# A change to a kernel

A Trainium2 kernel in raw Bass. Each change is traced through the code before it is run; then its result is given, and at the end why.

## The inputs

From the reference program:

~~~python
kernel_name = 'mk_dlrm_tower_d1_rec_r8_8b07ad'
~~~

The reference program's inputs, by name, type and shape:

~~~text
dense_ctx: float32 [2048, 16]
ids: int32 [2048, 39]
tbl_0: float32 [12500, 16]
tbl_1: float32 [1250, 16]
tbl_2: float32 [125000, 16]
tbl_3: float32 [1000, 16]
tbl_4: float32 [125000, 16]
tbl_5: float32 [12500, 16]
tbl_6: float32 [12500, 16]
tbl_7: float32 [1250, 16]
tbl_8: float32 [1250, 16]
tbl_9: float32 [1000, 16]
tbl_10: float32 [1000, 16]
tbl_11: float32 [1000, 16]
tbl_12: float32 [1000, 16]
tbl_13: float32 [1250, 16]
tbl_14: float32 [1250, 16]
tbl_15: float32 [1000, 16]
tbl_16: float32 [125000, 16]
tbl_17: float32 [12500, 16]
tbl_18: float32 [1250, 16]
tbl_19: float32 [1250, 16]
tbl_20: float32 [12500, 16]
tbl_21: float32 [125000, 16]
tbl_22: float32 [125000, 16]
tbl_23: float32 [1000, 16]
tbl_24: float32 [1250, 16]
tbl_25: float32 [1000, 16]
tbl_26: float32 [1000, 16]
tbl_27: float32 [1000, 16]
tbl_28: float32 [1000, 16]
tbl_29: float32 [12500, 16]
tbl_30: float32 [12500, 16]
tbl_31: float32 [1000, 16]
tbl_32: float32 [1000, 16]
tbl_33: float32 [12500, 16]
tbl_34: float32 [125000, 16]
tbl_35: float32 [125000, 16]
tbl_36: float32 [1250, 16]
tbl_37: float32 [1000, 16]
tbl_38: float32 [125000, 16]
W_top1: float32 [272, 512]
b_top1: float32 [512]
W_top2: float32 [512, 256]
b_top2: float32 [256]
W_top3: float32 [256, 1]
L0_rec_w0: float32 [39, 39, 128]
L0_rec_w1: float32 [39, 64, 128]
L0_rec_w2: float32 [39, 64, 128]
L0_rec_b0: float32 [128]
L0_rec_b1: float32 [128]
L0_rec_b2: float32 [128]
~~~

## The kernel

This version passes the check below.

~~~python
import concourse.bass as bass
from concourse import mybir
from contextlib import ExitStack
F32 = mybir.dt.float32
I32 = mybir.dt.int32
F32R = mybir.dt.float32r
ALU = mybir.AluOpType
ACT = mybir.ActivationFunctionType
AXIS = mybir.AxisListType
B, F, D, P = 2048, 39, 16, 128
S = 128
HALF = S // 2
GROUPS = B // P
CHUNKS = 4
CB = P // CHUNKS
N = CB * D
DIAG = 3
T0 = 7
R0 = DIAG * F
R0_LAST = 2 * F
TX = 20
WRAP = 20
COLS = B * D
QUAD = 4
RING = 4
SL0, SLX = -(-T0 // QUAD), TX // QUAD
SLC = SL0 + 2 * SLX
FIRST_TILE = (0, 4, 16, 8, 12)
SPLITS0 = [(0, 0, 2)]
SPLITSX = [(1, 0, 2), (2, 0, 2), (2, 3, 1), (3, 0, 2)]
EARLY = 3
SPLITS_C = len(SPLITS0) + 2 * len(SPLITSX)
PAIR_RING = 2
assert GROUPS and CHUNKS * sum(n == 2 for _, _, n in SPLITS0 + 2 * SPLITSX) % PAIR_RING == 0
SPLIT_TILES = [FIRST_TILE[k] + at + i for k, at, n in SPLITSX for i in range(n) if n == 2]
PLAIN_TILES = [t for t in range(TX - 1) if t not in SPLIT_TILES]
W_SPLITS = len(SPLIT_TILES) + 1
W_ORDER = (1, 2, 0)
X0_DIAG_DMAS, X0_PAIRS_DMAS, ST_DMAS = 2 * DIAG, 3, 4
RAW_DMAS, WEIGHT_DMAS, TOP_DMAS = 4, 8, 6
H1, H2, DENSE = 512, 256, 16
NB = 512
def top_order():
    steps = []
    for n in range(B // NB + 1):
        if n < B // NB:
            steps += [("h1", n, m) for m in range(H1 // P)]
        if n > 0:
            steps += [("h2", n - 1, m) for m in range(H2 // P)] + [("y", n - 1, 0)]
    return steps
TOP_ORDER = top_order()
TOP_STEPS = len(TOP_ORDER)
def last_h1(n):
    return TOP_ORDER.index(("h1", n, H1 // P - 1)) + 1
def build(nc, tables, ids, dense_t, w0f, w0s, w1, w2, b0, b1, b2, wt1, bt1, wt2, bt2, wt3, out):
    xt = nc.dram_tensor("x0_transposed", [F + WRAP, COLS], F32, kind="Internal").ap()
    ctx = ExitStack()
    with ctx:
        def sb(name, shape, dt=F32):
            return ctx.enter_context(nc.sbuf_tensor(name, shape, dt))
        def ps(name):
            return ctx.enter_context(nc.psum_tensor(name, [P, N], F32))
        def sem(name):
            return ctx.enter_context(nc.semaphore(name))
        x0_pairs = [sb(f"x0_pairs{i}", [P, TX, N]) for i in range(2)]
        x0_diag = sb("x0_diag", [P, T0 + 1, N])
        prod = sb("prod", [P, RING, QUAD, N])
        pair_hi = sb("pair_hi", [P, PAIR_RING, 2, N], F32R)
        pair_lo = sb("pair_lo", [P, PAIR_RING, 2, N], F32R)
        half_parts = sb("half_parts", [P, N], F32R)
        xk1 = sb("xk1", [P, N])
        xk2 = sb("xk2", [P, N])
        logit01 = sb("logit01", [P, CB + B])
        logit2 = sb("logit2", [P, CB + B])
        idx = sb("idx", [P, F], I32)
        emb = sb("emb", [P, F * D])
        stage = sb("stage", [P, CHUNKS, D // 2, CB])
        ident = sb("ident", [P, P])
        w0_sb = sb("w0_sb", [P, T0, S])
        w_plain = [sb(f"w{n}_plain", [P, len(PLAIN_TILES), S]) for n in (1, 2)]
        splits = [2, W_SPLITS, W_SPLITS]
        w_hi = [sb(f"w{n}_hi", [P, splits[n], S], F32R) for n in range(3)]
        w_lo = [sb(f"w{n}_lo", [P, splits[n], S], F32R) for n in range(3)]
        wt3_sb = sb("wt3_sb", [P, H2 // P])
        b0_sb = sb("b0_sb", [P, 1])
        b1_sb = sb("b1_sb", [P, 1])
        b2_sb = sb("b2_sb", [P, 1])
        bt1_sb = sb("bt1_sb", [P, H1 // P])
        bt2_sb = sb("bt2_sb", [P, H2 // P])
        w0_swapped = x0_pairs[1][0:R0, 0:2, :].rearrange("p a n -> p (a n)")[:, 0:T0 * S]
        w_raw = [x0_pairs[1][:, 2 + 2 * i:4 + 2 * i, :].rearrange("p a n -> p (a n)")[:, 0:W_SPLITS * S]
                 for i in range(2)]
        w_raw.insert(0, w0_sb[0:R0, 0:2, :].rearrange("p t s -> p (t s)"))
        def top_part(first, n):
            return x0_pairs[0][:, first:first + n, :].rearrange("p a n -> p (a n)")
        wt1a_sb, wt1b_sb, wt1c_sb = top_part(0, 1), top_part(1, 1), top_part(2, 1)[0:DENSE]
        wt2_sb = top_part(3, 2).rearrange("p (t n) -> p t n", n=H2)
        dense_sb = top_part(5, 4)[0:DENSE]
        h2_sb = top_part(9, 4).rearrange("p (i m n) -> p i m n", i=2, n=NB)
        y_sb = top_part(13, 4)[0:1]
        h1_sb = x0_diag[:].rearrange("p (i m) n -> p i m n", i=2)
        z = [ps("z0"), ps("z1"), ps("z2")]
        turned = [ps("turned0"), ps("turned1")]
        direct01 = [ps("direct01_0"), ps("direct01_1")]
        direct2 = ps("direct2")
        top = z + direct01 + [direct2]
        swapped_in = sem("swapped_in")
        raw_in = sem("raw_in")
        w0_summed = sem("w0_summed")
        w_hi_ready = sem("w_hi_ready")
        w_split = sem("w_split")
        weights_in = sem("weights_in")
        top_weights_in = sem("top_weights_in")
        ident_zero = sem("ident_zero")
        ident_ready = sem("ident_ready")
        idx_in = sem("idx_in")
        gather_started = sem("gather_started")
        gathered = sem("gathered")
        turned_ready = sem("turned_ready")
        stage_ready = sem("stage_ready")
        xt_stored = sem("xt_stored")
        x0_diag_in = sem("x0_diag_in")
        x0_pairs_in = [sem(f"x0_pairs_in{i}") for i in range(2)]
        prod_ready = sem("prod_ready")
        hi_ready = sem("hi_ready")
        lo_ready = sem("lo_ready")
        slot_free = sem("slot_free")
        xk_ready = [sem("xk1_ready"), sem("xk2_ready")]
        direct01_ready = sem("direct01_ready")
        direct2_ready = sem("direct2_ready")
        direct01_cleared = sem("direct01_cleared")
        summed01 = sem("summed01")
        summed2 = sem("summed2")
        h_ready = sem("h_ready")
        h_relu = sem("h_relu")
        y_stored = sem("y_stored")
        block = ctx.enter_context(nc.Block())
        @block.sync
        def _(sp):
            sp.dma_start(w0_swapped, w0s).then_inc(swapped_in, 16)
            sp.dma_start(w0_sb[0:R0].rearrange("p t s -> p (t s)"), w0f).then_inc(swapped_in, 16)
            plain = len(PLAIN_TILES)
            for n, w in enumerate((w1, w2)):
                raw = w_raw[n + 1].rearrange("p (t s) -> p t s", s=S)
                sp.dma_start(raw[:, 0:W_SPLITS - 1], w[:, plain:TX - 1]).then_inc(raw_in, 16)
                sp.dma_start(raw[:, W_SPLITS - 1], w[:, TX - 1]).then_inc(raw_in, 16)
            loads = [(w_plain[0][:], w1[:, 0:plain]), (w_plain[1][:], w2[:, 0:plain]),
                     (b0_sb[:], b0), (b1_sb[:], b1), (b2_sb[:], b2),
                     (bt1_sb[:], bt1), (bt2_sb[:], bt2), (wt3_sb[:], wt3)]
            assert len(loads) == WEIGHT_DMAS
            for dst, src in loads:
                sp.dma_start(dst, src).then_inc(weights_in, 16)
            slots_done = sp.alloc_register("slots_done")
            def ahead(value):
                return value if isinstance(value, int) else sp.snap(value)
            def store_group(bt):
                first = ahead(bt * (P * D))
                sp.wait_ge(stage_ready, 2 * (bt + 1))
                cols = xt[:, bass.ds(first, P * D)].rearrange(
                    "f (c e n) -> f c e n", c=CHUNKS, e=2)
                for half in range(2):
                    src = stage[half:2 * F:2].rearrange("p c d b -> p c (d b)")
                    sp.dma_start(cols[0:F, :, half, :], src).then_inc(xt_stored, 16)
                    sp.dma_start(cols[F:F + WRAP, :, half, :], src[0:WRAP]).then_inc(xt_stored, 16)
            def load_chunk(bt, c):
                first = ahead(bt * (P * D) + c * N)
                slots = (bt * CHUNKS + c) * SLC - SLC + SL0 + 1
                if not isinstance(bt, int):
                    sp.reg_mov(slots_done, slots)
                    slots = slots_done
                if c == 0:
                    sp.wait_ge(xt_stored, 16 * ST_DMAS * (bt + 1))
                if not (isinstance(bt, int) and bt == c == 0):
                    sp.wait_ge(prod_ready, slots)
                chunk = xt[:, bass.ds(first, N)]
                for i in range(DIAG):
                    rows = slice(i * F, (i + 1) * F)
                    shifted = bass.AP(tensor=chunk.tensor, offset=chunk[i:i + F].offset,
                                      ap=[[COLS, F], [DIAG * COLS, T0], [1, N]])
                    sp.dma_start(x0_diag[rows, 0:T0, :], shifted).then_inc(x0_diag_in, 16)
                    sp.dma_start(x0_diag[rows, T0, :], chunk[0:F]).then_inc(x0_diag_in, 16)
                buf, loaded = x0_pairs[c % 2], x0_pairs_in[c % 2]
                for half in range(2):
                    src = chunk[half:half + F - 1].rearrange("(t two) n -> t two n", two=2)[:, 0, :]
                    sp.dma_start(buf[half * HALF:(half + 1) * HALF, 0:TX - 1, :],
                                 src.partition_broadcast(HALF)).then_inc(loaded, 16)
                src = chunk[F - 1:F].rearrange("o n -> (o n)")
                sp.dma_start(buf[:, TX - 1, :], src.partition_broadcast(P)).then_inc(loaded, 16)
            def load_top():
                sp.wait_ge(prod_ready, (GROUPS * CHUNKS - 1) * SLC + SL0 + 1)
                loads = [
                    (wt1a_sb[0:HALF], wt1[HALF:P]), (wt1a_sb[HALF:P], wt1[0:HALF]),
                    (wt1b_sb, wt1[P:2 * P]), (wt1c_sb, wt1[2 * P:2 * P + DENSE]),
                    (wt2_sb, wt2.rearrange("(t p) n -> p t n", p=P)), (dense_sb, dense_t),
                ]
                assert len(loads) == TOP_DMAS
                for dst, src in loads:
                    sp.dma_start(dst, src).then_inc(top_weights_in, 16)
            store_group(0)
            sp.wait_ge(w0_summed, 1)
            sp.wait_ge(w_split, 3)
            load_chunk(0, 0)
            def group(bt, last):
                for c in range(CHUNKS):
                    if c == 2 and not last:
                        store_group(bt + 1)
                    if c < CHUNKS - 1:
                        load_chunk(bt, c + 1)
                    elif not last:
                        load_chunk(bt + 1, 0)
                    else:
                        load_top()
            with sp.Fori(0, GROUPS - 1) as bt:
                group(bt, False)
            group(GROUPS - 1, True)
            sp.wait_ge(h_relu, TOP_STEPS)
            sp.dma_start(out, y_sb).then_inc(y_stored, 16)
            sp.wait_ge(y_stored, 16)
        @block.gpsimd
        def _(pool):
            nc.gpsimd.memset(ident[:], 0.0).then_inc(ident_zero, 1)
            pool.wait_ge(ident_zero, 1)
            nc.gpsimd.affine_select(out=ident[:], in_=ident[:], compare_op=ALU.not_equal, fill=1.0,
                                    base=0, pattern=[[-1, P]], channel_multiplier=1
                                    ).then_inc(ident_ready, 1)
            def gather(bt, first):
                if not first:
                    pool.wait_ge(gathered, 16 * F * bt)
                    pool.sem_inc(gather_started, 1)
                pool.dma_start(idx[:], ids[bass.ds(bt * P, P), :]).then_inc(idx_in, 16)
                pool.wait_ge(idx_in, 16 * (bt + 1))
                if not first:
                    pool.wait_ge(turned_ready, 2 * bt)
                pool.sem_inc(gather_started, 1)
                for f in range(F):
                    nc.gpsimd.indirect_dma_start(
                        out=emb[:, f * D:(f + 1) * D], out_offset=None, in_=tables[f],
                        in_offset=bass.IndirectOffsetOnAxis(ap=idx[:, f:f + 1], axis=0),
                    ).then_inc(gathered, 16)
            gather(0, True)
            with pool.Fori(1, GROUPS) as bt:
                gather(bt, False)
        @block.vector
        def _(dve):
            nc.vector.memset(direct01[1][:], 0.0).then_inc(direct01_cleared, 1)
            nc.vector.memset(z[2][:], 0.0).then_inc(summed2, 1)
            dve.sem_inc(slot_free, RING)
            dve.wait_ge(swapped_in, 32)
            w0 = w0_sb[0:R0].rearrange("p t s -> p (t s)")
            nc.vector.tensor_tensor(w0, w0, w0_swapped, ALU.add).then_inc(w0_summed, 1)
            for i, n in enumerate(W_ORDER):
                rows = w_raw[n].shape[0]
                dve.wait_ge(w_hi_ready, i + 1)
                nc.vector.tensor_tensor(w_lo[n][0:rows].rearrange("p t s -> p (t s)"), w_raw[n],
                                        w_hi[n][0:rows].bitcast(F32).rearrange("p t s -> p (t s)"),
                                        ALU.subtract).then_inc(w_split, 1)
            def product(slot, pos, a, xk):
                rows, n = a.shape[0], a.shape[1]
                dve.wait_ge(slot_free, slot + 1)
                nc.vector.tensor_tensor(prod[0:rows, pos % RING, 0:n, :], a,
                                        xk.unsqueeze(1).broadcast_to([rows, n, N]),
                                        ALU.mult).then_inc(prod_ready, 1)
            def low_parts(split, rows, pos, at, n, pair):
                dve.wait_ge(hi_ready, split + 1)
                held = prod[:, pos % RING]
                if n == 1:
                    nc.vector.tensor_tensor(half_parts[HALF:P], held[HALF:P, at, :],
                                            half_parts[HALF:P].bitcast(F32),
                                            ALU.subtract).then_inc(lo_ready, 1)
                else:
                    nc.vector.tensor_tensor(pair_lo[0:rows, pair % PAIR_RING],
                                            held[0:rows, at:at + 2, :],
                                            pair_hi[0:rows, pair % PAIR_RING].bitcast(F32),
                                            ALU.subtract).then_inc(lo_ready, 1)
            def layer(splits, first_tile, tiles, rows, copies, xk, slot, pos, split, pair):
                for k, t in enumerate(first_tile):
                    product(slot + k, pos + k, copies[0:rows, t:min(t + QUAD, tiles), :], xk)
                    for at_slot, at, n in splits:
                        if at_slot == k - 1:
                            low_parts(split, rows, pos + at_slot, at, n, pair)
                            split = split + 1
                            pair += n == 2
                return split, pair
            def layer0(slot, pos, chunk, split, pair):
                dve.wait_ge(x0_diag_in, 16 * X0_DIAG_DMAS * (chunk + 1))
                return layer(SPLITS0, range(0, T0, QUAD), T0, R0, x0_diag, x0_diag[0:R0, T0, :],
                             slot, pos, split, pair)
            def sum01(chunk, c):
                nc.vector.tensor_reduce(logit01[:, bass.ds(chunk * CB, CB)],
                                        direct01[(c - 1) % 2][:].rearrange("p (d b) -> p b d", b=CB),
                                        AXIS.X, ALU.add).then_inc(summed01, 1)
            def sum2(chunk):
                dve.wait_ge(direct2_ready, chunk + 1)
                nc.vector.tensor_reduce(logit2[:, bass.ds(chunk * CB, CB)],
                                        direct2[:].rearrange("p (d b) -> p b d", b=CB),
                                        AXIS.X, ALU.add).then_inc(summed2, 1)
            dve.wait_ge(direct01_cleared, 1)
            layer0(0, 0, 0, 0, 0)
            def group(bt, last):
                pair = 1
                for c in range(CHUNKS):
                    chunk = bt * CHUNKS + c
                    slot, pos = SL0 + chunk * SLC, SL0 + c * SLC
                    split = len(SPLITS0) + chunk * SPLITS_C
                    copies = x0_pairs[c % 2]
                    dve.wait_ge(x0_pairs_in[c % 2],
                                16 * X0_PAIRS_DMAS * (bt * (CHUNKS // 2) + c // 2 + 1))
                    dve.wait_ge(xk_ready[0], chunk + 1)
                    split, pair = layer(SPLITSX, FIRST_TILE, TX, P, copies, xk1[:],
                                        slot, pos, split, pair)
                    slot, pos = slot + SLX, pos + SLX
                    if not (last and c == CHUNKS - 1):
                        split, pair = layer0(slot, pos, chunk + 1, split, pair)
                        slot, pos = slot + SL0, pos + SL0
                    sum2(chunk)
                    dve.wait_ge(direct01_ready, 2 * chunk + 1)
                    sum01(chunk, c)
                    dve.wait_ge(xk_ready[1], chunk + 1)
                    split, pair = layer(SPLITSX, FIRST_TILE, TX, P, copies, xk2[:],
                                        slot, pos, split, pair)
            with dve.Fori(0, GROUPS - 1) as bt:
                group(bt, False)
            group(GROUPS - 1, True)
            dve.wait_ge(direct01_ready, 2 * GROUPS * CHUNKS)
            sum01(GROUPS * CHUNKS, 0)
            sum2(GROUPS * CHUNKS)
        @block.scalar
        def _(act):
            def fill_stage(bt):
                if not (isinstance(bt, int) and bt == 0):
                    act.wait_ge(xt_stored, 16 * ST_DMAS * bt)
                for q in range(2):
                    act.wait_ge(turned_ready, 2 * bt + q + 1)
                    nc.scalar.copy(stage[0:2 * F, :, 4 * q:4 * q + 4, :].rearrange("p c d b -> p d c b"),
                                   turned[q][0:2 * F].rearrange("p (d c b) -> p d c b", d=4, c=CHUNKS)
                                   ).then_inc(stage_ready, 1)
            def round_splits(splits, rows, slot, pos, pair, held_by):
                for k, at, n in splits:
                    act.wait_ge(prod_ready, slot + k + 1)
                    held = prod[0:rows, (pos + k) % RING]
                    if n == 1:
                        nc.scalar.copy(half_parts[:], held[:, at, :]).then_inc(hi_ready, 1)
                    else:
                        act.wait_ge(slot_free, RING + held_by[-PAIR_RING] + 1)
                        nc.scalar.copy(pair_hi[0:rows, pair % PAIR_RING], held[:, at:at + 2, :]
                                       ).then_inc(hi_ready, 1)
                        held_by.append(slot + k)
                        pair += 1
                return pair
            def hand_on(layer, xk, b, slots):
                act.wait_ge(slot_free, RING + slots)
                nc.scalar.activation(xk[0:HALF], z[layer][0:HALF], ACT.Relu, bias=b[0:HALF])
                nc.scalar.activation(xk[HALF:P], z[layer][0:HALF], ACT.Relu, bias=b[0:HALF]
                                     ).then_inc(xk_ready[layer], 1)
            def direct_0(c):
                nc.scalar.activation(direct01[c % 2][HALF:P], z[0][HALF:P], ACT.Relu, bias=b0_sb[HALF:P]
                                     ).then_inc(direct01_ready, 1)
            def direct_2(chunk, slots):
                act.wait_ge(slot_free, RING + slots)
                act.wait_ge(summed2, chunk + 1)
                nc.scalar.activation(direct2[:], z[2][:], ACT.Relu, bias=b2_sb[:]
                                     ).then_inc(direct2_ready, 1)
            act.wait_ge(raw_in, 16 * RAW_DMAS)
            for n in W_ORDER:
                if n == 0:
                    act.wait_ge(w0_summed, 1)
                nc.scalar.copy(w_hi[n][0:w_raw[n].shape[0]].rearrange("p t s -> p (t s)"), w_raw[n]
                               ).then_inc(w_hi_ready, 1)
            act.wait_ge(weights_in, 16 * WEIGHT_DMAS)
            fill_stage(0)
            act.wait_ge(prod_ready, 1)
            nc.scalar.copy(pair_hi[0:R0, 0], prod[0:R0, 0, 0:2, :]).then_inc(hi_ready, 1)
            hand_on(0, xk1, b0_sb, SL0)
            direct_0(0)
            def group(bt, last):
                pair = 1
                before = SL0 + bt * CHUNKS * SLC
                held_by = [before - 3, before - 2]
                for c in range(CHUNKS):
                    chunk = bt * CHUNKS + c
                    slot, pos = SL0 + chunk * SLC, SL0 + c * SLC
                    pair = round_splits(SPLITSX[:EARLY], P, slot, pos, pair, held_by)
                    direct_2(chunk, slot)
                    pair = round_splits(SPLITSX[EARLY:], P, slot, pos, pair, held_by)
                    slot, pos = slot + SLX, pos + SLX
                    if not (last and c == CHUNKS - 1):
                        pair = round_splits(SPLITS0, R0, slot, pos, pair, held_by)
                    hand_on(1, xk2, b1_sb, slot)
                    nc.scalar.activation(direct01[c % 2][0:HALF], z[1][HALF:P], ACT.Relu, bias=b1_sb[HALF:P]
                                         ).then_inc(direct01_ready, 1)
                    if c == 1 and not last:
                        fill_stage(bt + 1)
                    if last and c == CHUNKS - 1:
                        round_splits(SPLITSX, P, slot, pos, pair, held_by)
                    else:
                        slot, pos = slot + SL0, pos + SL0
                        pair = round_splits(SPLITSX[:EARLY], P, slot, pos, pair, held_by)
                        hand_on(0, xk1, b0_sb, slot)
                        act.wait_ge(summed01, chunk + 1)
                        direct_0(c + 1)
                        pair = round_splits(SPLITSX[EARLY:], P, slot, pos, pair, held_by)
            with act.Fori(0, GROUPS - 1) as bt:
                group(bt, False)
            group(GROUPS - 1, True)
            direct_2(GROUPS * CHUNKS, SLC * CHUNKS * GROUPS)
            for step, (kind, n, m) in enumerate(TOP_ORDER):
                act.wait_ge(h_ready, step + 1)
                acc = top[step % len(top)]
                if kind == "h1":
                    nc.scalar.activation(h1_sb[:, n % 2, m, :], acc[:], ACT.Relu,
                                         bias=bt1_sb[:, m:m + 1]).then_inc(h_relu, 1)
                elif kind == "h2":
                    nc.scalar.activation(h2_sb[:, n % 2, m, :], acc[:], ACT.Relu,
                                         bias=bt2_sb[:, m:m + 1]).then_inc(h_relu, 1)
                else:
                    nc.scalar.copy(y_sb[:, n * NB:(n + 1) * NB], acc[0:1, :]).then_inc(h_relu, 1)
        @block.tensor
        def _(pe):
            def transpose_group(bt):
                pe.wait_ge(gathered, 16 * F * (bt + 1))
                if not (isinstance(bt, int) and bt == 0):
                    pe.wait_ge(stage_ready, 2 * bt)
                for d in range(D // 2):
                    ins = nc.tensor.transpose(turned[d // 4][0:2 * F, d % 4 * P:(d % 4 + 1) * P],
                                              emb[:, d:F * D:D // 2], ident[:])
                    if d % 4 == 3:
                        ins.then_inc(turned_ready, 1)
            def layer(n, splits, first_tile, weights, slot, pos, split, pair):
                whole, hi, lo = weights, w_hi[n], w_lo[n]
                last_slot = len(first_tile) - 1
                for k, t in enumerate(first_tile):
                    held = prod[:, (pos + k) % RING]
                    here = [s for s in splits if s[0] == k]
                    places = range(QUAD if n else min(QUAD, T0 - t))
                    plain = [i for i in places if not any(at <= i < at + m for _, at, m in here)]
                    pe.wait_ge(prod_ready, slot + k + 1)
                    for i in plain:
                        if n:
                            rows, w = P, whole[:, PLAIN_TILES.index(t + i), :]
                        else:
                            rows = R0_LAST if t + i == T0 - 1 else R0
                            w = whole[0:rows, t + i, :]
                        ins = nc.tensor.matmul(z[n][:], w, held[0:rows, i, :],
                                               start=(k == 0 and i == plain[0]),
                                               stop=(k == last_slot and not here and i == plain[-1]))
                    for s in here:
                        _, at, m = s
                        pe.wait_ge(lo_ready, split + 1)
                        if m == 1:
                            terms = [(lo[:, W_SPLITS - 1, :], half_parts[:]),
                                     (hi[:, W_SPLITS - 1, :], half_parts[:])]
                        else:
                            terms = []
                            for i in range(2):
                                j = SPLIT_TILES.index(t + at + i) if n else t + at + i
                                rows = P if n else R0
                                p_hi = pair_hi[0:rows, pair % PAIR_RING, i, :]
                                p_lo = pair_lo[0:rows, pair % PAIR_RING, i, :]
                                w_h, w_l = hi[0:rows, j, :], lo[0:rows, j, :]
                                terms += [(w_l, p_hi), (w_h, p_lo), (w_h, p_hi)]
                            pair += 1
                        for i, (w, x) in enumerate(terms):
                            ins = nc.tensor.matmul(z[n][:], w, x, start=False,
                                                   stop=(k == last_slot and s is here[-1]
                                                         and i == len(terms) - 1))
                        split = split + 1
                    ins.then_inc(slot_free, 1)
                return split, pair
            pe.wait_ge(ident_ready, 1)
            transpose_group(0)
            pe.wait_ge(w0_summed, 1)
            pe.wait_ge(w_split, 3)
            pe.wait_ge(weights_in, 16 * WEIGHT_DMAS)
            layer(0, SPLITS0, range(0, T0, QUAD), w0_sb, 0, 0, 0, 0)
            def group(bt, last):
                pair = 1
                for c in range(CHUNKS):
                    chunk = bt * CHUNKS + c
                    slot, pos = SL0 + chunk * SLC, SL0 + c * SLC
                    split = len(SPLITS0) + chunk * SPLITS_C
                    pe.wait_ge(direct01_ready, 2 * chunk + 1)
                    split, pair = layer(1, SPLITSX, FIRST_TILE, w_plain[0], slot, pos, split, pair)
                    slot, pos = slot + SLX, pos + SLX
                    if c == 1 and not last:
                        transpose_group(bt + 1)
                    if not (last and c == CHUNKS - 1):
                        split, pair = layer(0, SPLITS0, range(0, T0, QUAD), w0_sb,
                                            slot, pos, split, pair)
                        slot, pos = slot + SL0, pos + SL0
                    pe.wait_ge(direct2_ready, chunk + 1)
                    split, pair = layer(2, SPLITSX, FIRST_TILE, w_plain[1], slot, pos, split, pair)
            with pe.Fori(0, GROUPS - 1) as bt:
                group(bt, False)
            group(GROUPS - 1, True)
            pe.wait_ge(top_weights_in, 16 * TOP_DMAS)
            pe.wait_ge(summed01, GROUPS * CHUNKS + 1)
            pe.wait_ge(summed2, GROUPS * CHUNKS + 2)
            pe.wait_ge(direct2_ready, GROUPS * CHUNKS + 1)
            for step, (kind, n, m) in enumerate(TOP_ORDER):
                acc = top[step % len(top)]
                if step >= len(top):
                    pe.wait_ge(h_relu, step - len(top) + 1)
                cols, rows = slice(n * NB, (n + 1) * NB), slice(m * P, (m + 1) * P)
                if kind == "h1":
                    terms = [(wt1a_sb[:, rows], logit01[:, CB + n * NB:CB + (n + 1) * NB]),
                             (wt1b_sb[:, rows], logit2[:, CB + n * NB:CB + (n + 1) * NB]),
                             (wt1c_sb[:, rows], dense_sb[:, cols])]
                elif kind == "h2":
                    pe.wait_ge(h_relu, last_h1(n))
                    terms = [(wt2_sb[:, k, rows], h1_sb[:, n % 2, k, :]) for k in range(H1 // P)]
                else:
                    pe.wait_ge(h_relu, step)
                    terms = [(wt3_sb[:, k:k + 1], h2_sb[:, n % 2, k, :]) for k in range(H2 // P)]
                for k, (w, x) in enumerate(terms):
                    ins = nc.tensor.matmul(acc[0:w.shape[1]], w, x, start=(k == 0),
                                           stop=(k == len(terms) - 1))
                ins.then_inc(h_ready, 1)
def kernel(**inputs):
    import numpy as np
    import concourse.bacc as bacc
    from concourse.bass_utils import run_bass_kernel_spmd
    raw = {k: np.asarray(v) for k, v in inputs.items()}
    h = np.arange(F)
    w0 = raw["L0_rec_w0"]
    w0f = np.zeros((R0, T0, S), w0.dtype)
    w0s = np.zeros((R0, T0, S), w0.dtype)
    for j in range(F // 2 + 1):
        t, rows = j // DIAG, slice(j % DIAG * F, (j % DIAG + 1) * F)
        w0f[rows, t] = w0[h, (h + j) % F]
        if j > 0:
            w0s[rows, t] = w0[(h + j) % F, h]
    def by_tile(w):
        rows = w.reshape(F * HALF, S)
        tiles = [rows[t * P:(t + 1) * P] for t in PLAIN_TILES + SPLIT_TILES]
        tiles.append(np.concatenate([rows[(TX - 1) * P:]] * 2))
        return np.ascontiguousarray(np.stack(tiles, axis=1))
    arrays = {f"in_tbl_{f}": raw[f"tbl_{f}"] for f in range(F)}
    arrays.update(
        in_ids=raw["ids"],
        in_dense_t=np.ascontiguousarray(raw["dense_ctx"].T),
        in_w0f=w0f.reshape(R0, T0 * S),
        in_w0s=w0s.reshape(R0, T0 * S),
        in_w1=by_tile(raw["L0_rec_w1"]),
        in_w2=by_tile(raw["L0_rec_w2"]),
        in_b0=raw["L0_rec_b0"].reshape(S, 1),
        in_b1=raw["L0_rec_b1"].reshape(S, 1),
        in_b2=raw["L0_rec_b2"].reshape(S, 1),
        in_wt1=raw["W_top1"],
        in_bt1=np.ascontiguousarray(raw["b_top1"].reshape(H1 // P, P).T),
        in_wt2=raw["W_top2"],
        in_bt2=np.ascontiguousarray(raw["b_top2"].reshape(H2 // P, P).T),
        in_wt3=np.ascontiguousarray(raw["W_top3"].reshape(H2 // P, P).T),
    )
    nc = bacc.Bacc("TRN2", target_bir_lowering=False, num_devices=1)
    aps = {k: nc.dram_tensor(k, a.shape, mybir.dt.from_np(a.dtype), kind="ExternalInput").ap()
           for k, a in arrays.items()}
    out = nc.dram_tensor("out_y", (1, B), F32, kind="ExternalOutput").ap()
    names = ["ids", "dense_t", "w0f", "w0s", "w1", "w2", "b0", "b1", "b2",
             "wt1", "bt1", "wt2", "bt2", "wt3"]
    build(nc, [aps[f"in_tbl_{f}"] for f in range(F)], *(aps["in_" + k] for k in names), out)
    r = run_bass_kernel_spmd(nc, [arrays], core_ids=[0])
    return r.results[0]["out_y"].reshape(B, 1)
~~~

## The check

Each version is built for the chip and then run in the instruction-level simulator with its race detector on. The run must end, and the outputs must be finite and agree with the reference within bounds. A version can fail by a data race, a semaphore race, a deadlock, NaN or inf, wrong values, a read of memory that it has not written, or a refusal by the build. The simulator fills memory that was never written with NaN and refuses most reads of bytes that still belong to an earlier tile.

## Change 1, to the kernel above

~~~diff
--- before.py
+++ after.py
@@ -26,16 +26,18 @@
 SL0, SLX = -(-T0 // QUAD), TX // QUAD
 SLC = SL0 + 2 * SLX
 FIRST_TILE = (0, 4, 16, 8, 12)
-SPLITS0 = [(0, 0, 2)]
-SPLITSX = [(1, 0, 2), (2, 0, 2), (2, 3, 1), (3, 0, 2)]
+SPLITS0 = []
+SPLITSX = [(1, 0, 2), (2, 0, 2), (2, 3, 1), (3, 0, 2), (4, 0, 2)]
 EARLY = 3
 SPLITS_C = len(SPLITS0) + 2 * len(SPLITSX)
+GATHERS_AHEAD = 28
+GATHERS_AT = [list(r) for r in (range(28, 34), range(34, 39), [], range(0, 8), range(8, 13),
+                                range(13, 18), range(18, 23), range(23, 28))]
 PAIR_RING = 2
 assert GROUPS and CHUNKS * sum(n == 2 for _, _, n in SPLITS0 + 2 * SPLITSX) % PAIR_RING == 0
 SPLIT_TILES = [FIRST_TILE[k] + at + i for k, at, n in SPLITSX for i in range(n) if n == 2]
 PLAIN_TILES = [t for t in range(TX - 1) if t not in SPLIT_TILES]
 W_SPLITS = len(SPLIT_TILES) + 1
-W_ORDER = (1, 2, 0)
 X0_DIAG_DMAS, X0_PAIRS_DMAS, ST_DMAS = 2 * DIAG, 3, 4
 RAW_DMAS, WEIGHT_DMAS, TOP_DMAS = 4, 8, 6
 H1, H2, DENSE = 512, 256, 16
@@ -68,8 +70,7 @@
         pair_hi = sb("pair_hi", [P, PAIR_RING, 2, N], F32R)
         pair_lo = sb("pair_lo", [P, PAIR_RING, 2, N], F32R)
         half_parts = sb("half_parts", [P, N], F32R)
-        xk1 = sb("xk1", [P, N])
-        xk2 = sb("xk2", [P, N])
+        direct01 = [sb(f"direct01_{i}", [P, N]) for i in range(2)]
         logit01 = sb("logit01", [P, CB + B])
         logit2 = sb("logit2", [P, CB + B])
         idx = sb("idx", [P, F], I32)
@@ -78,9 +79,8 @@
         ident = sb("ident", [P, P])
         w0_sb = sb("w0_sb", [P, T0, S])
         w_plain = [sb(f"w{n}_plain", [P, len(PLAIN_TILES), S]) for n in (1, 2)]
-        splits = [2, W_SPLITS, W_SPLITS]
-        w_hi = [sb(f"w{n}_hi", [P, splits[n], S], F32R) for n in range(3)]
-        w_lo = [sb(f"w{n}_lo", [P, splits[n], S], F32R) for n in range(3)]
+        w_hi = [sb(f"w{n}_hi", [P, W_SPLITS, S], F32R) for n in (1, 2)]
+        w_lo = [sb(f"w{n}_lo", [P, W_SPLITS, S], F32R) for n in (1, 2)]
         wt3_sb = sb("wt3_sb", [P, H2 // P])
         b0_sb = sb("b0_sb", [P, 1])
         b1_sb = sb("b1_sb", [P, 1])
@@ -88,9 +88,8 @@
         bt1_sb = sb("bt1_sb", [P, H1 // P])
         bt2_sb = sb("bt2_sb", [P, H2 // P])
         w0_swapped = x0_pairs[1][0:R0, 0:2, :].rearrange("p a n -> p (a n)")[:, 0:T0 * S]
-        w_raw = [x0_pairs[1][:, 2 + 2 * i:4 + 2 * i, :].rearrange("p a n -> p (a n)")[:, 0:W_SPLITS * S]
+        w_raw = [x0_pairs[1][:, 2 + 3 * i:5 + 3 * i, :].rearrange("p a n -> p (a n)")[:, 0:W_SPLITS * S]
                  for i in range(2)]
-        w_raw.insert(0, w0_sb[0:R0, 0:2, :].rearrange("p t s -> p (t s)"))
         def top_part(first, n):
             return x0_pairs[0][:, first:first + n, :].rearrange("p a n -> p (a n)")
         wt1a_sb, wt1b_sb, wt1c_sb = top_part(0, 1), top_part(1, 1), top_part(2, 1)[0:DENSE]
@@ -101,9 +100,9 @@
         h1_sb = x0_diag[:].rearrange("p (i m) n -> p i m n", i=2)
         z = [ps("z0"), ps("z1"), ps("z2")]
         turned = [ps("turned0"), ps("turned1")]
-        direct01 = [ps("direct01_0"), ps("direct01_1")]
-        direct2 = ps("direct2")
-        top = z + direct01 + [direct2]
+        xk0 = ps("xk0")
+        xk1, xk2 = ps("xk1"), ps("xk2")
+        top = z + [xk0, xk1, xk2]
         swapped_in = sem("swapped_in")
         raw_in = sem("raw_in")
         w0_summed = sem("w0_summed")
@@ -114,7 +113,7 @@
         ident_zero = sem("ident_zero")
         ident_ready = sem("ident_ready")
         idx_in = sem("idx_in")
-        gather_started = sem("gather_started")
+        waits_held = sem("waits_held")
         gathered = sem("gathered")
         turned_ready = sem("turned_ready")
         stage_ready = sem("stage_ready")
@@ -125,6 +124,7 @@
         hi_ready = sem("hi_ready")
         lo_ready = sem("lo_ready")
         slot_free = sem("slot_free")
+        xk0_ready = sem("xk0_ready")
         xk_ready = [sem("xk1_ready"), sem("xk2_ready")]
         direct01_ready = sem("direct01_ready")
         direct2_ready = sem("direct2_ready")
@@ -141,7 +141,7 @@
             sp.dma_start(w0_sb[0:R0].rearrange("p t s -> p (t s)"), w0f).then_inc(swapped_in, 16)
             plain = len(PLAIN_TILES)
             for n, w in enumerate((w1, w2)):
-                raw = w_raw[n + 1].rearrange("p (t s) -> p t s", s=S)
+                raw = w_raw[n].rearrange("p (t s) -> p t s", s=S)
                 sp.dma_start(raw[:, 0:W_SPLITS - 1], w[:, plain:TX - 1]).then_inc(raw_in, 16)
                 sp.dma_start(raw[:, W_SPLITS - 1], w[:, TX - 1]).then_inc(raw_in, 16)
             loads = [(w_plain[0][:], w1[:, 0:plain]), (w_plain[1][:], w2[:, 0:plain]),
@@ -150,6 +150,7 @@
             assert len(loads) == WEIGHT_DMAS
             for dst, src in loads:
                 sp.dma_start(dst, src).then_inc(weights_in, 16)
+            sums_done = sp.alloc_register("sums_done")
             slots_done = sp.alloc_register("slots_done")
             def ahead(value):
                 return value if isinstance(value, int) else sp.snap(value)
@@ -164,14 +165,16 @@
                     sp.dma_start(cols[F:F + WRAP, :, half, :], src[0:WRAP]).then_inc(xt_stored, 16)
             def load_chunk(bt, c):
                 first = ahead(bt * (P * D) + c * N)
-                slots = (bt * CHUNKS + c) * SLC - SLC + SL0 + 1
+                sums = bt * CHUNKS + c
+                slots = sums * SLC - SLC + SL0 + 1
                 if not isinstance(bt, int):
+                    sp.reg_mov(sums_done, sums)
                     sp.reg_mov(slots_done, slots)
-                    slots = slots_done
+                    sums, slots = sums_done, slots_done
                 if c == 0:
                     sp.wait_ge(xt_stored, 16 * ST_DMAS * (bt + 1))
                 if not (isinstance(bt, int) and bt == c == 0):
-                    sp.wait_ge(prod_ready, slots)
+                    sp.wait_ge(summed2, sums)
                 chunk = xt[:, bass.ds(first, N)]
                 for i in range(DIAG):
                     rows = slice(i * F, (i + 1) * F)
@@ -179,6 +182,8 @@
                                       ap=[[COLS, F], [DIAG * COLS, T0], [1, N]])
                     sp.dma_start(x0_diag[rows, 0:T0, :], shifted).then_inc(x0_diag_in, 16)
                     sp.dma_start(x0_diag[rows, T0, :], chunk[0:F]).then_inc(x0_diag_in, 16)
+                if not (isinstance(bt, int) and bt == c == 0):
+                    sp.wait_ge(prod_ready, slots)
                 buf, loaded = x0_pairs[c % 2], x0_pairs_in[c % 2]
                 for half in range(2):
                     src = chunk[half:half + F - 1].rearrange("(t two) n -> t two n", two=2)[:, 0, :]
@@ -198,7 +203,7 @@
                     sp.dma_start(dst, src).then_inc(top_weights_in, 16)
             store_group(0)
             sp.wait_ge(w0_summed, 1)
-            sp.wait_ge(w_split, 3)
+            sp.wait_ge(w_split, 2)
             load_chunk(0, 0)
             def group(bt, last):
                 for c in range(CHUNKS):
@@ -223,36 +228,68 @@
             nc.gpsimd.affine_select(out=ident[:], in_=ident[:], compare_op=ALU.not_equal, fill=1.0,
                                     base=0, pattern=[[-1, P]], channel_multiplier=1
                                     ).then_inc(ident_ready, 1)
-            def gather(bt, first):
+            def start_group(bt, first):
                 if not first:
                     pool.wait_ge(gathered, 16 * F * bt)
-                    pool.sem_inc(gather_started, 1)
+                    pool.sem_inc(waits_held, 1)
                 pool.dma_start(idx[:], ids[bass.ds(bt * P, P), :]).then_inc(idx_in, 16)
                 pool.wait_ge(idx_in, 16 * (bt + 1))
                 if not first:
                     pool.wait_ge(turned_ready, 2 * bt)
-                pool.sem_inc(gather_started, 1)
-                for f in range(F):
+                pool.sem_inc(waits_held, 1)
+            def gather(fields):
+                for f in fields:
                     nc.gpsimd.indirect_dma_start(
                         out=emb[:, f * D:(f + 1) * D], out_offset=None, in_=tables[f],
                         in_offset=bass.IndirectOffsetOnAxis(ap=idx[:, f:f + 1], axis=0),
                     ).then_inc(gathered, 16)
-            gather(0, True)
-            with pool.Fori(1, GROUPS) as bt:
-                gather(bt, False)
+            def low_parts(pos, split, pair):
+                for i, (k, at, n) in enumerate(SPLITSX):
+                    pool.wait_ge(hi_ready, split + i + 1)
+                    held = prod[:, (pos + k) % RING]
+                    if n == 1:
+                        nc.gpsimd.tensor_tensor(half_parts[HALF:P], held[HALF:P, at, :],
+                                                half_parts[HALF:P].bitcast(F32),
+                                                ALU.subtract).then_inc(lo_ready, 1)
+                    else:
+                        nc.gpsimd.tensor_tensor(pair_lo[:, pair % PAIR_RING], held[:, at:at + 2, :],
+                                                pair_hi[:, pair % PAIR_RING].bitcast(F32),
+                                                ALU.subtract).then_inc(lo_ready, 1)
+                        pair += 1
+                return pair
+            def group(bt, fields_at):
+                pair = 0
+                for c in range(CHUNKS):
+                    split = (bt * CHUNKS + c) * SPLITS_C
+                    for layer in range(2):
+                        between = SLX + (SL0 if layers_between(bt, c) else 0)
+                        pair = low_parts(SL0 + c * SLC + layer * between,
+                                         split + layer * len(SPLITSX), pair)
+                        fields = fields_at[2 * c + layer]
+                        if fields and fields[0] == 0:
+                            start_group(bt + 2, False)
+                        gather(fields)
+            def layers_between(bt, c):
+                return not (isinstance(bt, int) and bt == GROUPS - 1 and c == CHUNKS - 1)
+            start_group(0, True)
+            gather(range(F))
+            start_group(1, False)
+            gather(range(0, GATHERS_AHEAD))
+            with pool.Fori(0, GROUPS - 2) as bt:
+                group(bt, GATHERS_AT)
+            group(GROUPS - 2, GATHERS_AT[:2] + [[]] * (2 * CHUNKS - 2))
+            group(GROUPS - 1, [[]] * (2 * CHUNKS))
         @block.vector
         def _(dve):
             nc.vector.memset(direct01[1][:], 0.0).then_inc(direct01_cleared, 1)
-            nc.vector.memset(z[2][:], 0.0).then_inc(summed2, 1)
             dve.sem_inc(slot_free, RING)
             dve.wait_ge(swapped_in, 32)
             w0 = w0_sb[0:R0].rearrange("p t s -> p (t s)")
             nc.vector.tensor_tensor(w0, w0, w0_swapped, ALU.add).then_inc(w0_summed, 1)
-            for i, n in enumerate(W_ORDER):
-                rows = w_raw[n].shape[0]
-                dve.wait_ge(w_hi_ready, i + 1)
-                nc.vector.tensor_tensor(w_lo[n][0:rows].rearrange("p t s -> p (t s)"), w_raw[n],
-                                        w_hi[n][0:rows].bitcast(F32).rearrange("p t s -> p (t s)"),
+            for n in range(2):
+                dve.wait_ge(w_hi_ready, n + 1)
+                nc.vector.tensor_tensor(w_lo[n][:].rearrange("p t s -> p (t s)"), w_raw[n],
+                                        w_hi[n][:].bitcast(F32).rearrange("p t s -> p (t s)"),
                                         ALU.subtract).then_inc(w_split, 1)
             def product(slot, pos, a, xk):
                 rows, n = a.shape[0], a.shape[1]
@@ -260,31 +297,12 @@
                 nc.vector.tensor_tensor(prod[0:rows, pos % RING, 0:n, :], a,
                                         xk.unsqueeze(1).broadcast_to([rows, n, N]),
                                         ALU.mult).then_inc(prod_ready, 1)
-            def low_parts(split, rows, pos, at, n, pair):
-                dve.wait_ge(hi_ready, split + 1)
-                held = prod[:, pos % RING]
-                if n == 1:
-                    nc.vector.tensor_tensor(half_parts[HALF:P], held[HALF:P, at, :],
-                                            half_parts[HALF:P].bitcast(F32),
-                                            ALU.subtract).then_inc(lo_ready, 1)
-                else:
-                    nc.vector.tensor_tensor(pair_lo[0:rows, pair % PAIR_RING],
-                                            held[0:rows, at:at + 2, :],
-                                            pair_hi[0:rows, pair % PAIR_RING].bitcast(F32),
-                                            ALU.subtract).then_inc(lo_ready, 1)
-            def layer(splits, first_tile, tiles, rows, copies, xk, slot, pos, split, pair):
+            def layer(first_tile, tiles, rows, copies, xk, slot, pos):
                 for k, t in enumerate(first_tile):
                     product(slot + k, pos + k, copies[0:rows, t:min(t + QUAD, tiles), :], xk)
-                    for at_slot, at, n in splits:
-                        if at_slot == k - 1:
-                            low_parts(split, rows, pos + at_slot, at, n, pair)
-                            split = split + 1
-                            pair += n == 2
-                return split, pair
-            def layer0(slot, pos, chunk, split, pair):
-                dve.wait_ge(x0_diag_in, 16 * X0_DIAG_DMAS * (chunk + 1))
-                return layer(SPLITS0, range(0, T0, QUAD), T0, R0, x0_diag, x0_diag[0:R0, T0, :],
-                             slot, pos, split, pair)
+            def layer0(slot, pos, chunk):
+                dve.wait_ge(xk0_ready, chunk + 1)
+                layer(range(0, T0, QUAD), T0, R0, x0_diag, xk0[0:R0], slot, pos)
             def sum01(chunk, c):
                 nc.vector.tensor_reduce(logit01[:, bass.ds(chunk * CB, CB)],
                                         direct01[(c - 1) % 2][:].rearrange("p (d b) -> p b d", b=CB),
@@ -292,32 +310,29 @@
             def sum2(chunk):
                 dve.wait_ge(direct2_ready, chunk + 1)
                 nc.vector.tensor_reduce(logit2[:, bass.ds(chunk * CB, CB)],
-                                        direct2[:].rearrange("p (d b) -> p b d", b=CB),
+                                        z[2][:].rearrange("p (d b) -> p b d", b=CB),
                                         AXIS.X, ALU.add).then_inc(summed2, 1)
             dve.wait_ge(direct01_cleared, 1)
-            layer0(0, 0, 0, 0, 0)
+            layer0(0, 0, 0)
+            nc.vector.memset(z[2][:], 0.0).then_inc(summed2, 1)
             def group(bt, last):
-                pair = 1
                 for c in range(CHUNKS):
                     chunk = bt * CHUNKS + c
                     slot, pos = SL0 + chunk * SLC, SL0 + c * SLC
-                    split = len(SPLITS0) + chunk * SPLITS_C
                     copies = x0_pairs[c % 2]
                     dve.wait_ge(x0_pairs_in[c % 2],
                                 16 * X0_PAIRS_DMAS * (bt * (CHUNKS // 2) + c // 2 + 1))
                     dve.wait_ge(xk_ready[0], chunk + 1)
-                    split, pair = layer(SPLITSX, FIRST_TILE, TX, P, copies, xk1[:],
-                                        slot, pos, split, pair)
+                    layer(FIRST_TILE, TX, P, copies, xk1[:], slot, pos)
                     slot, pos = slot + SLX, pos + SLX
                     if not (last and c == CHUNKS - 1):
-                        split, pair = layer0(slot, pos, chunk + 1, split, pair)
+                        layer0(slot, pos, chunk + 1)
                         slot, pos = slot + SL0, pos + SL0
                     sum2(chunk)
                     dve.wait_ge(direct01_ready, 2 * chunk + 1)
                     sum01(chunk, c)
                     dve.wait_ge(xk_ready[1], chunk + 1)
-                    split, pair = layer(SPLITSX, FIRST_TILE, TX, P, copies, xk2[:],
-                                        slot, pos, split, pair)
+                    layer(FIRST_TILE, TX, P, copies, xk2[:], slot, pos)
             with dve.Fori(0, GROUPS - 1) as bt:
                 group(bt, False)
             group(GROUPS - 1, True)
@@ -352,30 +367,30 @@
                 nc.scalar.activation(xk[0:HALF], z[layer][0:HALF], ACT.Relu, bias=b[0:HALF])
                 nc.scalar.activation(xk[HALF:P], z[layer][0:HALF], ACT.Relu, bias=b[0:HALF]
                                      ).then_inc(xk_ready[layer], 1)
+            def copy_xk0(chunk):
+                act.wait_ge(x0_diag_in, 16 * X0_DIAG_DMAS * (chunk + 1))
+                nc.scalar.copy(xk0[0:R0], x0_diag[0:R0, T0, :]).then_inc(xk0_ready, 1)
             def direct_0(c):
                 nc.scalar.activation(direct01[c % 2][HALF:P], z[0][HALF:P], ACT.Relu, bias=b0_sb[HALF:P]
                                      ).then_inc(direct01_ready, 1)
             def direct_2(chunk, slots):
                 act.wait_ge(slot_free, RING + slots)
                 act.wait_ge(summed2, chunk + 1)
-                nc.scalar.activation(direct2[:], z[2][:], ACT.Relu, bias=b2_sb[:]
+                nc.scalar.activation(z[2][:], z[2][:], ACT.Relu, bias=b2_sb[:]
                                      ).then_inc(direct2_ready, 1)
             act.wait_ge(raw_in, 16 * RAW_DMAS)
-            for n in W_ORDER:
-                if n == 0:
-                    act.wait_ge(w0_summed, 1)
-                nc.scalar.copy(w_hi[n][0:w_raw[n].shape[0]].rearrange("p t s -> p (t s)"), w_raw[n]
+            for n in range(2):
+                nc.scalar.copy(w_hi[n][:].rearrange("p t s -> p (t s)"), w_raw[n]
                                ).then_inc(w_hi_ready, 1)
             act.wait_ge(weights_in, 16 * WEIGHT_DMAS)
             fill_stage(0)
-            act.wait_ge(prod_ready, 1)
-            nc.scalar.copy(pair_hi[0:R0, 0], prod[0:R0, 0, 0:2, :]).then_inc(hi_ready, 1)
+            copy_xk0(0)
             hand_on(0, xk1, b0_sb, SL0)
             direct_0(0)
             def group(bt, last):
-                pair = 1
+                pair = 0
                 before = SL0 + bt * CHUNKS * SLC
-                held_by = [before - 3, before - 2]
+                held_by = [before - 2, before - 1]
                 for c in range(CHUNKS):
                     chunk = bt * CHUNKS + c
                     slot, pos = SL0 + chunk * SLC, SL0 + c * SLC
@@ -384,7 +399,7 @@
                     pair = round_splits(SPLITSX[EARLY:], P, slot, pos, pair, held_by)
                     slot, pos = slot + SLX, pos + SLX
                     if not (last and c == CHUNKS - 1):
-                        pair = round_splits(SPLITS0, R0, slot, pos, pair, held_by)
+                        copy_xk0(chunk + 1)
                     hand_on(1, xk2, b1_sb, slot)
                     nc.scalar.activation(direct01[c % 2][0:HALF], z[1][HALF:P], ACT.Relu, bias=b1_sb[HALF:P]
                                          ).then_inc(direct01_ready, 1)
@@ -426,7 +441,7 @@
                     if d % 4 == 3:
                         ins.then_inc(turned_ready, 1)
             def layer(n, splits, first_tile, weights, slot, pos, split, pair):
-                whole, hi, lo = weights, w_hi[n], w_lo[n]
+                whole, hi, lo = weights, w_hi[n - 1], w_lo[n - 1]
                 last_slot = len(first_tile) - 1
                 for k, t in enumerate(first_tile):
                     held = prod[:, (pos + k) % RING]
@@ -452,11 +467,10 @@
                         else:
                             terms = []
                             for i in range(2):
-                                j = SPLIT_TILES.index(t + at + i) if n else t + at + i
-                                rows = P if n else R0
-                                p_hi = pair_hi[0:rows, pair % PAIR_RING, i, :]
-                                p_lo = pair_lo[0:rows, pair % PAIR_RING, i, :]
-                                w_h, w_l = hi[0:rows, j, :], lo[0:rows, j, :]
+                                j = SPLIT_TILES.index(t + at + i)
+                                p_hi = pair_hi[:, pair % PAIR_RING, i, :]
+                                p_lo = pair_lo[:, pair % PAIR_RING, i, :]
+                                w_h, w_l = hi[:, j, :], lo[:, j, :]
                                 terms += [(w_l, p_hi), (w_h, p_lo), (w_h, p_hi)]
                             pair += 1
                         for i, (w, x) in enumerate(terms):
@@ -469,11 +483,11 @@
             pe.wait_ge(ident_ready, 1)
             transpose_group(0)
             pe.wait_ge(w0_summed, 1)
-            pe.wait_ge(w_split, 3)
+            pe.wait_ge(w_split, 2)
             pe.wait_ge(weights_in, 16 * WEIGHT_DMAS)
             layer(0, SPLITS0, range(0, T0, QUAD), w0_sb, 0, 0, 0, 0)
             def group(bt, last):
-                pair = 1
+                pair = 0
                 for c in range(CHUNKS):
                     chunk = bt * CHUNKS + c
                     slot, pos = SL0 + chunk * SLC, SL0 + c * SLC
@@ -487,7 +501,7 @@
                         split, pair = layer(0, SPLITS0, range(0, T0, QUAD), w0_sb,
                                             slot, pos, split, pair)
                         slot, pos = slot + SL0, pos + SL0
-                    pe.wait_ge(direct2_ready, chunk + 1)
+                    pe.wait_ge(summed2, chunk + 2)
                     split, pair = layer(2, SPLITSX, FIRST_TILE, w_plain[1], slot, pos, split, pair)
             with pe.Fori(0, GROUPS - 1) as bt:
                 group(bt, False)
~~~

### Trace

**Step 1. Inventory, in diff order.**
- Constants: `SPLITS0` is empty, `SPLITSX` gains `(4, 0, 2)`, `GATHERS_AHEAD`/`GATHERS_AT` are new, `W_ORDER` goes.
- SBUF: `xk1`, `xk2` leave and two `direct01` tensors enter; `w_hi`/`w_lo` exist for layers 1 and 2 only; `w_raw` slices become 3 tiles wide.
- PSUM: `direct01` and `direct2` leave; `xk0`, `xk1`, `xk2` enter, also in `top`.
- Semaphores: `xk0_ready` new, `waits_held` renamed.
- SP: diagonal loads wait on `summed2`, pair loads on `prod_ready`; `w_split` waits become 2.
- Pool: gathers split into pieces, `low_parts` arrives.
- DVE: `low_parts` leaves, `layer0` reads `xk0`, the `z[2]` memset moves, `sum2` reads `z[2]`.
- ACT: `copy_xk0`, `direct_2` in place, `held_by` and `pair` start values.
- PE: `w_hi[n - 1]`, `pair = 0`, wait on `summed2` before layer 2.

**Step 2. Space.** PSUM: 3 + 2 + 3 = 8 banks of 2 KiB, exactly full. SBUF bytes per partition: x0_pairs 81920, x0_diag 16384, prod 32768, pair_hi/lo 16384, half_parts 2048, direct01 4096, logits 16640, idx 156, emb 2496, stage 4096, ident 512, w0_sb 3584, w_plain 2·11·512 = 11264, w_hi/w_lo 4·9·512 = 18432, small tensors 44. The total is 210824. The old total had w_plain 13312 and splits 16384, the same 29696. The limit of about 208 KiB is 212992, so it fits as before.

**Step 3. Tile indices.** Split tiles: k=1 gives 4,5; k=2 gives 16,17; k=3 gives 8,9; k=4 gives 12,13. That is 8, so `W_SPLITS` = 9 and 11 tiles stay plain. Raw width 9·128 = 1152 fits 1536; the slices 2:5 and 5:8 miss `w0_swapped` at 0:2. In slot k=4 the plain places are 2,3 and the group stops at the last term of `here[-1]`. For layer 0, `w_hi[n - 1]` is `w_hi[-1]`, but `here` is empty, so it is never used; start falls on k=0,i=0 and stop on k=1,i=2.

**Step 4. Counts.** `SPLITS_C` = 10 and `SLC` = 12. ACT raises `hi_ready` 5 times per layer. Pool waits `split + i + 1`: chunk 0 layer one 1..5, layer two 6..10; chunk 1 starts at 11. PE starts its `split` at chunk·10. Pool positions are 2 + 12c, then +7; for the last chunk `layers_between` is false and +5 matches ACT and PE. A group is 48 slots, divisible by 4. Four pairs per layer keep `pair` even at each group start.

**Step 5. Can `pair_hi` or `pair_lo` be overwritten early?** The last two pair slots of a group are k=3 and k=4 of layer 2, i.e. before−2 and before−1, as `held_by` says. At group 0 they are 0 and 1, harmlessly. ACT waits `slot_free` for the user two pairs back; Pool writes `pair_lo` only after the `hi_ready` that follows. That orders it behind PE's reads.

**Step 6. Can `half_parts` be overwritten early?** ACT waits only for product h. That product waited `slot_free` ≥ h+1, so PE had finished slot h−4. The preceding user is h−5 or h−7, hence finished. Pool reads `prod` before `lo_ready`, which PE awaits in the same slot before freeing it.

**Step 7. Is the GpSimd operation legal?** `prod`, `pair_hi`, `half_parts` and `pair_lo` are all SBUF, so the PSUM ban is not met. Each core works on its own 16 partitions, and no subtraction reads another Pool subtraction's output. The output dtype is F32R; the Trainium skill does not say whether Pool rounds it as DVE does. This stays a small residual risk.

**Step 8. `x0_diag` reuse.** Loading chunk k waits `summed2` ≥ k. The memset counts 1 and sum2(j) brings j+2. For k=1 the memset follows layer0(0); for k=5, sum2(3) follows layer0(4). DVE's queue is strict FIFO, and the counted instruction is a later one on it. ACT's read of row T0 precedes `xk0_ready`, on which those products waited. `x0_pairs` keeps its `prod_ready` wait: load k waits for the first layer-1 product of k−1, after every use in k−2.

**Step 9. `xk0`.** Writer `copy_xk0(k)` waits 96·(k+1) on `x0_diag_in`; those DMAs were issued after `summed2` ≥ k, hence after layer0(k−1) read `xk0`. DVE has one PSUM input and one SBUF input, as the PSUM page's limit of one PSUM tensor allows. DVE dropped its own DMA wait, but ACT's wait precedes `xk0_ready`.

**Step 10. `xk1`, `xk2` in PSUM.** `hand_on` waits for PE to have finished all prior slots, so every product that read the old value is complete. Neither bank has PE traffic before the top. ACT writes F32, legal.

**Step 11. `z[2]` in place.** Chunk 0: memset (1), direct_2(0) needs ≥ 1, sum2(0) makes 2, PE needs `chunk + 2` = 2. Chunk 63: sum2 makes 65, PE needs 65; final direct_2 needs 65, final sum2 makes 66, and the top waits 66. ACT, DVE and PE take turns on the bank. The top's use of `xk0..xk2` also follows 66.

**Step 12. Gathers.** The pieces are 28–33, 34–38, none, then 0–7, 8–12, 13–17, 18–22, 23–27: 39 in all. Group 0 finishes fields of group 1 in chunk 0, before PE transposes them in chunk 1. `start_group(bt + 2)` waits `gathered` 624·(bt+2) and `turned_ready` 2·(bt+2), both met by transpose_group(bt+1). Group 13 starts group 15; group 14 completes it. `idx` is rewritten only after all gathers landed.

**Step 13. Does anything wait in a circle?** At c=1 Pool has delivered the layer-2 low parts before `start_group`, and the transposes it awaits come before layer 2 on PE. ACT's `copy_xk0(chunk+1)` needs sum2(chunk−1), already behind DVE. For chunk 3's load, SP's store needs `fill_stage`, done by ACT in chunk 1. DVE's sum2(chunk) needs layer0(chunk+1), which PE serves before its `summed2` wait. Pair loads await layer 1 of the previous chunk, needing nothing later from SP. No circle appears.

**Step 14. `direct01` in SBUF.** direct_0(c+1) still waits `summed01` ≥ chunk+1, and the memset is covered by `direct01_cleared` through the products. The moved `w_raw` regions are protected: load 1 follows the memset, itself behind both weight subtractions.

**Step 15. Weighing.** No ordering or index fault is found. The riskiest new access is ACT's write of `xk0` beside DVE's reads; `sp.wait_ge(summed2, sums)` closes it through the diagonal DMAs. What remains is F32R output on GpSimd and the many register-valued waits in Pool's loop. The forecast is a pass.

Verdict before the run: it passes the check (chance of passing: 85 in 100).

### Result

The version failed with a data race.

~~~text
RaceCondition: Serialization hazard (Pool instruction with Q7 core 4 reading SBUF partitions 64-79 then Pool instruction with Q7 core 0 reading SBUF partitions 64-79): the earlier instruction completes at semaphore $111 >= 1072 and engine Pool has only waited for $111 >= 624 when the current instruction issues; two Q7 cores both reading, or both writing, the same 16 SBUF partitions at the same time can corrupt data and hang the Pool engine (seen on trn2 hardware). Make the Pool engine wait for the earlier instruction's completion before it issues the current one.
Earlier instruction:
I-519 :  PL DMACopy out=[dt.float32@emb_set+432:[[624, 128], [1, 16]]] in=[dt.float32@in_tbl_27_set:[[16, 1000], [1, 16]], dt.int32@idx_set+27:[[39, 128], [1, 1]], R[Pool_last_index_517]] queue=qPoolDynamic mode=Copy oob_is_err=True cce_op=AluOpType.bypass single_packet=False ant_dge_precooked=False  update:S[gathered]+=16
Current instruction:
I-540 :  PL TensorTensor wait:S[hi_ready]>=R[Pool_tmp_537] out=[dt.float32r@half_parts_set+32768:[[512, 64], [1, 512]]] in=[dt.float32@prod_set+525824:[[8192, 64], [1, 512]], dt.float32@half_parts_set+32768:[[512, 64], [1, 512]]] op=AluOpType.subtract  update:S[lo_ready]++1
~~~

## Trying a fix

The message names I-519, the gather of field 27, complete at $111 >= 1072 (`gathered`: 624 + 28·16), while Pool has waited only for 624. Its `idx` rows 64-79 are read by core 4. I-540 is the `n == 1` subtraction; the change moved it to Pool on `HALF:P`. Cores count from an operand's start partition, so core 0 reads rows 64-79. Step 7's same-partitions claim misses this offset. The full-width pair subtractions next to it likewise use core 4 there. A repair can give those rows one core, or add completion waits in both directions. Starting at partition 0 supplies the first without waits. It is valid: tile 19's weights, its x0 row and `xk` are identical in both halves, so hi and lo parts can exchange halves.

~~~diff
--- before.py
+++ after.py
@@ -249,6 +249,6 @@
                     held = prod[:, (pos + k) % RING]
                     if n == 1:
-                        nc.gpsimd.tensor_tensor(half_parts[HALF:P], held[HALF:P, at, :],
-                                                half_parts[HALF:P].bitcast(F32),
+                        nc.gpsimd.tensor_tensor(half_parts[0:HALF], held[0:HALF, at, :],
+                                                half_parts[0:HALF].bitcast(F32),
                                                 ALU.subtract).then_inc(lo_ready, 1)
                     else:
~~~

Every Pool compute operand now starts at partition 0, so core k serves rows 16k to 16k+15 in gathers, pair subtractions and the half subtraction alike. PE still sums low and high weights against both halves, now with low values below and high values above. No count, wait or byte total changes. The remaining risk is a second fault behind the first, in the long Pool loop or F32R output; the traced orders look closed. Chance of passing: 86 in 100.

The patched version passed the check.

The run confirms that starting the half-height subtraction at partition 0 removes the reported conflict, and that the outputs stay within bounds with the halves exchanged; the patched version was not run on a chip. The patch cures the fault and adds no wait, so gathers and subtractions may still overlap, and nothing of the change is given up. No other Pool compute operand starts off partition 0.

## Why change 1 failed

The rule, from the message, is that two Q7 cores must not both read, or both write, the same 16 partitions at once. No data need pass between the two instructions, and the `hi_ready` wait on I-540 does not order the gather I-519.

Before the change `low_parts` ran on DVE, and Pool's own compute instructions started at partition 0. A chip would be exposed too: the message says this can corrupt data and hang the Pool engine.

The trace in hindsight. Step 7 took the start-0 map for every operand. Its words "Each core works on its own 16 partitions" do not hold for `held[HALF:P, at, :]`, where core 0 serves partitions 64 to 79. It then tested only whether one subtraction reads another's output, leaving out two cores that share partitions without any data dependency.

Step 12 counted the gather pieces and their completion before the transposes and the `idx` rewrite. It never asked which gathers are outstanding when `low_parts` issues. The printed code shows it: `gather(range(0, GATHERS_AHEAD))` is followed directly by the group loop, whose first subtractions have no Pool wait before them but those on `hi_ready`.

The symmetry that the patched version uses was also in print: `by_tile` stacks the last weight rows twice, and `hand_on` fills both halves of `xk` from the same rows of `z`. The residual doubt about F32R output on Pool was not what failed. The space sum of 210824 bytes recounts correctly.

To carry over. When compute moves onto Pool, list each operand's start partition. Where two Pool instructions, gathers included, both read, or both write, the same partitions from different starts, make the starts agree or require a wait on the earlier one's completion, even when no data passes between them.
